# A change to a kernel

A Trainium2 kernel in Tile. Each change is traced through the code before it is run; then its result is given, and at the end why.

## The inputs

From the reference program:

~~~python
kernel_name = 'mk_seq_postln_d2_jaxref_r8_0ca6f2'
~~~

The reference program's inputs, by name, type and shape:

~~~text
L0_attn_x: float32 [8, 512, 128]
L0_attn_W_qkv: float32 [384, 128]
L0_attn_b_qkv: float32 [384]
L0_attn_W_out: float32 [128, 128]
L0_attn_b_out: float32 [128]
L0_ffn_w_gate: float32 [352, 128]
L0_ffn_w_up: float32 [352, 128]
L0_ffn_w_down: float32 [128, 352]
L1_attn_W_qkv: float32 [384, 128]
L1_attn_b_qkv: float32 [384]
L1_attn_W_proj: float32 [128, 128]
L1_attn_b_proj: float32 [128]
L1_ffn_wqkv: float32 [2, 128, 1536]
L1_ffn_q_scale: float32 [2, 64]
L1_ffn_k_scale: float32 [2, 64]
L1_ffn_wo: float32 [2, 512, 128]
L1_ffn_ln_g: float32 [2, 128]
L1_ffn_ln_b: float32 [2, 128]
L1_ffn_w1: float32 [2, 128, 682]
L1_ffn_b1: float32 [2, 682]
L1_ffn_w2: float32 [2, 341, 128]
L1_ffn_b2: float32 [2, 128]
~~~

## The kernel

This version passes the check below.

~~~python
from contextlib import ExitStack
import numpy as np
import concourse.bass as bass
import concourse.tile as tile
from concourse import mybir
from concourse._compat import with_exitstack
F32 = mybir.dt.float32
F32R = mybir.dt.float32r
BF16 = mybir.dt.bfloat16
I32 = mybir.dt.int32
AF = mybir.ActivationFunctionType
ALU = mybir.AluOpType
AX = mybir.AxisListType
PSUM = bass.MemoryType.PSUM
P = 128
B, S, D = 8, 512, 128
NT = S // P
G = 4
LN_EPS = 1e-5
C_ID, C_TRI, C_SEL, C_MASK0, C_MASK, C_ROT = 0, 128, 256, 512, 640, 768
C_ALL = C_ROT + 4 * NT * 64
W_Q, W_K, W_V, W_O, W_ALL = 0, 128, 256, 384, 512
NI = 352
F_ALL = 2 * 3 * P + NI
I_CH = [(0, 128), (128, 128), (256, 96)]
HID = 341
H_CH = [(0, 128), (128, 128), (256, 85)]
HEADS, DH, INNER = 8, 64, 512
@with_exitstack
def body(ctx, tc, x, consts, rows, wa0, wa1, acols, bo, wf, wqkv, wo, w1, w2, cols, b2r, qs, ks, out):
    nc = tc.nc
    outer = ctx.enter_context(tc.tile_pool(name="outer", bufs=1))
    xn = outer.tile([P, B * NT, D], F32, name="xn")
    xs = outer.tile([P, B * NT, D], F32, name="xs")
    cst = outer.tile([P, C_ROT], F32, name="cst")
    acol = outer.tile([P, 2, 4], F32, name="acol")
    rowq = outer.tile([16, S], F32R, name="rowq")
    rowk = outer.tile([17, S], F32R, name="rowk")
    sel = outer.tile([P, 2 * P], BF16, name="sel")
    tri = outer.tile([P, P], BF16, name="tri")
    wa = [outer.tile([P, W_ALL], F32, name=f"wa{i}") for i in range(2)]
    wqkv_s = outer.tile([P, 2, 3 * INNER], F32, name="wqkv_s")
    wo_s = outer.tile([P, 2, 4, D], F32, name="wo_s")
    w1_s = outer.tile([P, 2, 2 * HID], F32, name="w1_s")
    w2_s = outer.tile([P, 2, 3, D], F32, name="w2_s")
    cols_s = outer.tile([P, 2, 8], F32, name="cols_s")
    stats = outer.tile([P, B * NT, 2], F32, name="stats")
    xv = x.rearrange("b (c p) d -> p b c d", p=P)
    nc.sync.dma_start(out=cst[:, 0:C_MASK0], in_=consts[:, 0:C_MASK0])
    nc.sync.dma_start(out=xn[:, 0:NT, :], in_=xv[:, 0])
    nc.scalar.dma_start(out=wa[0], in_=wa0)
    nc.scalar.dma_start(out=acol, in_=acols)
    half = outer.tile([P, NT], F32, name="half")
    nc.vector.memset(half, -0.5)
    ident = cst[:, C_ID : C_ID + P]
    nc.vector.tensor_copy(sel, cst[:, C_SEL : C_SEL + 2 * P])
    nc.vector.tensor_copy(tri, cst[:, C_TRI : C_TRI + P])
    with tc.tile_pool(name="rw", bufs=1) as once:
        raw = once.tile([17, 2, S], F32, name="raw")
        nc.scalar.dma_start(out=raw, in_=rows)
        nc.vector.tensor_copy(rowq, raw[0:16, 0, :])
        nc.vector.tensor_copy(rowk, raw[:, 1, :])
    held = lambda **k: tc.keep_in_program_order(nc.sync.dma_start(**k))
    def load_late():
        for b in range(1, B):
            held(out=xn[:, b * NT : (b + 1) * NT, :], in_=xv[:, b])
        held(out=cst[:, C_MASK0:C_ROT], in_=consts[:, C_MASK0:C_ROT])
        held(out=wa[1], in_=wa1)
        held(out=wqkv_s, in_=wqkv.rearrange("l p f -> p l f"))
        held(out=wo_s, in_=wo.rearrange("l (c p) d -> p l c d", p=P))
        held(out=w1_s, in_=w1.rearrange("l p f -> p l f"))
        held(out=w2_s, in_=w2.rearrange("l (c p) d -> p l c d", p=P))
        held(out=cols_s, in_=cols)
    def add_and_stats(pool, ps, base, b, c0, n):
        i0 = b * NT + c0
        nc.vector.tensor_tensor(xs[:, i0 : i0 + n, :], ps, base[:, i0 : i0 + n, :], ALU.add)
        bn = pool.tile([P, n, 6], F32, tag="bn", name="bn", bufs=2)
        for c in range(n):
            nc.vector.bn_stats(bn[:, c, :], xs[:, i0 + c, :])
        for c in range(n):
            nc.vector.bn_aggr(stats[:, i0 + c, :], bn[:, c, :])
    def layernorm(pool, b, on_act=False):
        r = pool.tile([P, NT], F32, tag="rstd", name="rstd", bufs=2)
        nc.gpsimd.tensor_scalar_add(r, stats[:, b * NT : (b + 1) * NT, 1], LN_EPS)
        nc.gpsimd.tensor_tensor(r, r, half, ALU.pow)
        if on_act:
            m = pool.tile([P, NT], F32, tag="mr", name="mr", bufs=2)
            nc.gpsimd.tensor_tensor(m, stats[:, b * NT : (b + 1) * NT, 0], r, ALU.mult)
            nc.gpsimd.tensor_scalar_mul(m, m, -1.0)
            for c in range(NT):
                i = b * NT + c
                nc.scalar.activation(xn[:, i, :], xs[:, i, :], AF.Identity, bias=m[:, c : c + 1], scale=r[:, c : c + 1])
            return
        for c in range(NT):
            i = b * NT + c
            nc.gpsimd.tensor_scalar(
                xn[:, i, :], xs[:, i, :], stats[:, i, 0:1], r[:, c : c + 1], ALU.subtract, ALU.mult
            )
    def attention(li, alibi, qs_, ks_, late=None):
        w, col = wa[li], acol[:, li]
        mm = lambda *a, **k: tc.keep_in_program_order(nc.tensor.matmul(*a, **k))
        tr = lambda *a, **k: tc.keep_in_program_order(nc.tensor.transpose(*a, **k))
        with ExitStack() as st:
            pool = lambda name, bufs, **k: st.enter_context(tc.tile_pool(name=f"{name}{li}", bufs=bufs, **k))
            const, work = pool("ac", 1), pool("aw", 2)
            dram = pool("ad", 2, space=bass.MemoryType.DRAM)
            p_s, p_t, p_av = pool("as", 2, space=PSUM), pool("at", 3, space=PSUM), pool("aav", 1, space=PSUM)
            bank = lambda name: p_t.tile([P, S], F32, tag="t", name=name)
            bvb = const.tile([P, P], F32, name="bvb")
            nc.vector.tensor_copy(bvb, col[:, 3:4].broadcast_to([P, P]))
            crow = const.tile([P, P], F32, name="crow")
            nc.scalar.dma_start(out=crow, in_=bo[li].partition_broadcast(P))
            qb = const.tile([P, 1], F32, name="qb")
            nc.vector.tensor_tensor(qb, col[:, 0:1], col[:, 1:2], ALU.mult)
            va = []
            for i in range(2):
                v = const.tile([P, NT, 16, 32], F32, name=f"va{i}")
                nc.gpsimd.memset(v, 0.0)
                nc.gpsimd.memset(v[:, :, :, 8:9], 1.0)
                va.append(v)
            def begin_x(b, h):
                ps = bank("xt_ps")
                for c in range(NT):
                    tr(ps[:, c * P : (c + 1) * P], xn[:, b * NT + c, :], ident)
                h["xT"] = work.tile([P, S], F32, tag="xT", name="xT", bufs=1)
                nc.scalar.copy(h["xT"], ps)
            def begin_qk(b, h, n):
                ps = bank("qk_ps")
                mm(ps, lhsT=w[:, n * P : (n + 1) * P], rhs=h["xT"], start=True, stop=True)
                t = work.tile([P, S], F32, tag=f"x{n}", name="x", bufs=1)
                if n == 0:
                    nc.scalar.activation(t, ps, AF.Identity, bias=qb, scale=col[:, 0:1])
                else:
                    nc.scalar.activation(t, ps, AF.Identity, bias=col[:, 2:3])
                parts = work.tile([P, 2, S], F32R, tag=f"hl{n}", name="parts", bufs=1)
                hi, lo = parts[:, 0, :], parts[:, 1, :]
                nc.gpsimd.tensor_copy(hi, t)
                nc.gpsimd.tensor_tensor(lo, t, hi.bitcast(F32), ALU.subtract)
                far = dram.tile([2, 2, 64, S], F32R, tag=f"far{n}", name="far")
                for j in range(2):
                    nc.sync.dma_start(
                        out=far[j].bitcast(F32).rearrange("a c t -> c a t"), in_=parts[64 * j : 64 * j + 64].bitcast(F32)
                    )
                h["far", n] = far
            def load_qk(b, h, n, part):
                dst, pp = (qs_, ks_)[n][b % 2], slice(4 * part, 4 * part + 4)
                for j in range(2):
                    both = h["far", n][j].bitcast(F32).rearrange("a (p d) t -> a d p t", d=8)
                    for r in range(4):
                        at = 64 * j + 8 * r
                        nc.sync.dma_start(
                            out=dst[at : at + 8, pp].bitcast(F32), in_=both[r // 2 if n == 0 else r % 2][:, pp]
                        )
            def begin_v(b, h):
                h["o"] = work.tile([P, NT, P], F32, tag="o", name="o", bufs=3)
                ps = bank("v_ps").rearrange("p (c d) -> p c d", c=NT)
                for c in range(NT):
                    mm(ps[:, c, :], lhsT=h["xT"][:, c * P : (c + 1) * P], rhs=w[:, W_V : W_V + P], start=True, stop=True)
                nc.scalar.copy(va[b % 2][:, :, :, 0:8], ps.rearrange("p c (h d) -> p c h d", d=8))
            def with_bias(b):
                for c in range(NT):
                    nc.gpsimd.tensor_tensor(xs[:, b * NT + c, :], xn[:, b * NT + c, :], crow, ALU.add)
            def corrected(ps, lo, at, stop):
                for a in range(2):
                    for j in range(2):
                        r = slice(64 * j, 64 * j + 64)
                        mm(
                            ps[j][:, lo + 64 * a : lo + 64 * a + 64], lhsT=sel[r, a * P : (a + 1) * P],
                            rhs=tri[r, at : at + 64], start=False, stop=stop and a == 1, skip_group_check=True,
                        )
            def step(u, i, v, k):
                if u:
                    blk, pp = i // 2, i % 2
                    p, lo = 2 * u["g"] + pp, (i // 2) * P
                    q, kk = qs_[u["b"] % 2], ks_[u["b"] % 2]
                    both = p_s.tile([P, 2, S], F32, tag="s", name="s_ps")
                    ps = [both[:, j, :] for j in range(2)]
                    for j in range(2):
                        r = slice(64 * j, 64 * j + 63)
                        mm(
                            ps[j], lhsT=q[r, p, lo : lo + P], rhs=kk[r, p, :], start=True, stop=not alibi,
                            skip_group_check=True,
                        )
                    if alibi:
                        corrected(ps, lo, 0, True)
                if v:
                    vp, vlo = 2 * v["g"] + k % 2, (k // 2) * P
                    q, kk = qs_[v["b"] % 2], ks_[v["b"] % 2]
                    ts = [bank("t_ps") for j in range(2)]
                    for j in range(2):
                        r = slice(64 * j, 64 * j + 64)
                        mm(
                            ts[j], lhsT=kk[r, vp, vlo : vlo + P], rhs=q[r, vp, :], start=True, stop=not alibi,
                            skip_group_check=True,
                        )
                if u:
                    if i == 0:
                        u["m"] = work.tile([P, 2, 2, NT], F32, tag="m", name="m")
                    nc.vector.tensor_reduce(u["m"][:, :, pp, blk], both, AX.X, ALU.max)
                if v:
                    if alibi:
                        corrected(ts, vlo, 64, True)
                    for j in range(2):
                        e = work.tile([P, S], F32, tag="e", name="e", bufs=13)
                        nc.scalar.activation(e, ts[j], AF.Exp, scale=float(SLOPES[2 * vp + j]) if alibi else 1.0)
                        v["e"].append(e)
            def shift(u):
                ps = bank("m_ps")[0:16, 0:P]
                tr(ps, u["m"].rearrange("p j a c -> p (j a c)"), ident)
                mt = work.tile([16, P], F32R, tag="mt", name="mt")
                nc.scalar.copy(mt, ps)
                q, g = qs_[u["b"] % 2], u["g"]
                for j in range(2):
                    at = 64 * j + 63
                    nc.gpsimd.dma_start(
                        out=q[at : at + 1, 2 * g : 2 * g + 2, :].bitcast(F32).rearrange("o a (c t) -> o (a c) t", t=P),
                        in_=mt[8 * j : 8 * j + 8, :].bitcast(F32),
                    )
            def values(u, blk):
                if blk == 0:
                    u["av"] = p_av.tile([P, S], F32, tag="av", name="av")
                for r in range(4):
                    mm(
                        u["av"][32 * r : 32 * r + 32, :], lhsT=va[u["b"] % 2][:, blk, 4 * u["g"] + r, :],
                        rhs=u["e"][4 * blk + r], start=(blk == 0), stop=(blk == NT - 1),
                    )
                if blk == NT - 1:
                    u["avs"] = work.tile([P, S], F32, tag="avs", name="avs")
                    nc.scalar.copy(u["avs"], u["av"])
            def divide(u):
                ps = bank("o_ps").rearrange("p (n r c) -> p n r c", n=NT, r=4)
                for c in range(NT):
                    tr(ps[:, c, :, :].rearrange("p r c -> p (r c)"), u["avs"][:, c * P : (c + 1) * P], ident)
                den = work.tile([P, NT, 4], F32, tag="den", name="den")
                nc.vector.reciprocal(den, ps[:, :, :, 8])
                g = u["g"]
                nc.vector.tensor_tensor(
                    u["h"]["o"][:, :, g * 32 : (g + 1) * 32].rearrange("p c (r d) -> p c r d", d=8),
                    ps[:, :, :, 0:8],
                    den.unsqueeze(3).broadcast_to([P, NT, 4, 8]),
                    ALU.mult,
                )
                u["e"] = u["av"] = u["avs"] = None
            def end_o(h):
                ps = bank("ot_ps")
                for c in range(NT):
                    tr(ps[:, c * P : (c + 1) * P], h["o"][:, c, :], ident)
                h["oT"] = work.tile([P, S], F32, tag="oT", name="oT", bufs=1)
                nc.scalar.copy(h["oT"], ps)
            def end_y(b, h):
                ps = bank("y_ps").rearrange("p (c d) -> p c d", c=NT)
                for c in range(NT):
                    mm(
                        ps[:, c, :], lhsT=h["oT"][:, c * P : (c + 1) * P], rhs=w[:, W_O : W_O + P], start=True, stop=True
                    )
                add_and_stats(work, ps, xs, b, 0, NT)
                layernorm(work, b)
            LAG, NU = 16, 2 * NT
            todo = {}
            later = lambda s, f, *a: todo.setdefault(s, []).append((f, a))
            batch, units = [{} for _ in range(B)], []
            for n in range(B * G):
                b, g = divmod(n, G)
                units.append({"b": b, "g": g, "h": batch[b], "e": []})
                s, z = n * NU, n * NU + LAG
                later(s + 9, shift, units[n])
                later(z + 12, divide, units[n])
                for blk in range(NT):
                    later(z + 2 * blk + 4, values, units[n], blk)
                if g == 0 and b + 1 < B:
                    early = max(s - 10, 1)
                    later(early, begin_x, b + 1, batch[b + 1])
                    later(early + 2, begin_qk, b + 1, batch[b + 1], 0)
                    later(early + 4, begin_qk, b + 1, batch[b + 1], 1)
                    for part in range(2):
                        for j in range(2):
                            later(s + 6 + 12 * part + 2 * j, load_qk, b + 1, batch[b + 1], j, part)
                    later(s + 20, begin_v, b + 1, batch[b + 1])
                    later(s + 20, with_bias, b + 1)
                if g == G - 1:
                    later(z + 15, end_o, batch[b])
                    later(z + 18, end_y, b, batch[b])
            begin_x(0, batch[0])
            begin_qk(0, batch[0], 0)
            begin_qk(0, batch[0], 1)
            for part in range(2):
                for j in range(2):
                    load_qk(0, batch[0], j, part)
            begin_v(0, batch[0])
            ps = bank("c_ps")[:, 0:P]
            mm(ps, lhsT=bvb, rhs=w[:, W_O : W_O + P], start=True, stop=True)
            nc.vector.tensor_tensor(crow, ps, crow, ALU.add)
            with_bias(0)
            if late:
                late()
            for s in range(B * G * NU + LAG + 20):
                n, i = divmod(s, NU)
                m, k = divmod(s - LAG, NU)
                step(units[n] if n < B * G else None, i, units[m] if 0 <= m < B * G else None, k)
                for f, a in todo.pop(s, []):
                    f(*a)
            assert not todo
    def ffn0():
        with ExitStack() as st:
            pool = lambda name, bufs, **k: st.enter_context(tc.tile_pool(name=f"f{name}", bufs=bufs, **k))
            const, work = pool("c", 1), pool("w", 2)
            p_g, p_t = pool("g", 2, space=PSUM), pool("t", 4, space=PSUM)
            def quantized(src, n, tag):
                nb = n // 16
                blocks = lambda t: t.rearrange("p (n k) -> p n k", k=16)
                over = lambda t: t.unsqueeze(2).broadcast_to([P, nb, 16])
                tile_ = lambda name, w: work.tile([P, w], F32, tag=f"{name}{tag}", name=name)
                sc, inv, y, m = tile_("sc", nb), tile_("inv", nb), tile_("y", n), tile_("m", n)
                nc.vector.tensor_reduce(sc, blocks(src), AX.X, ALU.max, apply_absolute_value=True)
                nc.vector.tensor_scalar(sc, sc, float(np.float32(1.0) / np.float32(6.0)), 1e-12, ALU.mult, ALU.max)
                nc.vector.reciprocal(inv, sc)
                nc.vector.tensor_scalar_mul(inv, inv, 1.0 - 2.0**-23)
                nc.gpsimd.tensor_tensor(blocks(y), blocks(src), over(inv), ALU.mult)
                nc.vector.tensor_single_scalar(m.bitcast(I32), y.bitcast(I32), 0x7F800000, ALU.bitwise_and)
                nc.vector.tensor_scalar(m, m, 1.0, 1.5 * 2.0**22, ALU.max, ALU.mult)
                nc.vector.tensor_tensor(y, y, m, ALU.add)
                nc.vector.tensor_tensor(y, y, m, ALU.subtract)
                nc.gpsimd.tensor_tensor(blocks(y), blocks(y), over(sc), ALU.mult)
                return y
            wgu = const.tile([P, 2, NI], F32, name="wgu")
            wd = const.tile([P, 3, D], F32, name="wd")
            wraw = const.tile([P, F_ALL], F32, name="wraw")
            nc.sync.dma_start(out=wraw, in_=wf)
            for j in range(2):
                wq = quantized(wraw[:, j * 3 * P : (j + 1) * 3 * P], 3 * P, "w")
                ps = p_t.tile([P, 3 * P], F32, tag="tr", name="w_ps")
                for c in range(3):
                    nc.tensor.transpose(ps[:, c * P : (c + 1) * P], wq[:, c * P : (c + 1) * P], ident)
                nc.scalar.copy(wgu[:, j, :], ps[:, 0:NI])
            wq = quantized(wraw[:, 6 * P : F_ALL], NI, "w")
            ps = p_t.tile([P, 3, P], F32, tag="tr", name="wd_ps")
            for c, (at, n) in enumerate(I_CH):
                nc.tensor.transpose(ps[0:n, c, :], wq[:, at : at + n], ident)
            for c, (at, n) in enumerate(I_CH):
                nc.scalar.copy(wd[0:n, c, :], ps[0:n, c, :])
            def begin(b):
                return quantized(xn[:, b * NT : (b + 1) * NT, :].rearrange("p c d -> p (c d)"), S, "x")
            def gated(b, xq):
                ps = p_t.tile([P, S], F32, tag="tr", name="xq_ps")
                for c in range(NT):
                    nc.tensor.transpose(ps[:, c * P : (c + 1) * P], xq[:, c * P : (c + 1) * P], ident)
                xqT = work.tile([P, S], F32, tag="xqT", name="xqT")
                nc.scalar.copy(xqT, ps)
                hq = []
                for half in range(2):
                    h = work.tile([P, 2, NI], F32, tag="h", name="h")
                    for t in range(2):
                        c = 2 * half + t
                        gp = p_g.tile([P, NI], F32, tag="g", name="gp")
                        up = p_g.tile([P, NI], F32, tag="u", name="up")
                        for j, ps in enumerate((gp, up)):
                            nc.tensor.matmul(
                                ps, lhsT=xqT[:, c * P : (c + 1) * P], rhs=wgu[:, j, :], start=True, stop=True
                            )
                        si = work.tile([P, NI], F32, tag="si", name="si")
                        nc.scalar.activation(si, gp, AF.Silu)
                        nc.vector.tensor_tensor(h[:, t, :], up, si, ALU.mult)
                    hq.append(quantized(h.rearrange("p t i -> p (t i)"), 2 * NI, "h"))
                return hq
            def down(b, hq):
                for half in range(2):
                    hT = work.tile([P, 3, 2, P], F32, tag="hT", name="hT")
                    for c, (at, n) in enumerate(I_CH):
                        ps = p_t.tile([P, 2, P], F32, tag="tr", name="hq_ps")
                        for t in range(2):
                            nc.tensor.transpose(ps[0:n, t, :], hq[half][:, t * NI + at : t * NI + at + n], ident)
                        nc.scalar.copy(hT[0:n, c], ps[0:n])
                    yp = p_t.tile([P, 2, D], F32, tag="tr", name="yp")
                    for t in range(2):
                        for c, (at, n) in enumerate(I_CH):
                            nc.tensor.matmul(
                                yp[:, t, :], lhsT=hT[0:n, c, t, :], rhs=wd[0:n, c, :], start=(c == 0), stop=(c == 2)
                            )
                    add_and_stats(work, yp, xn, b, 2 * half, 2)
                layernorm(work, b, on_act=True)
            xq = begin(0)
            before = None
            for b in range(B):
                hq = gated(b, xq)
                if b + 1 < B:
                    xq = begin(b + 1)
                if before:
                    down(*before)
                before = (b, hq)
            down(*before)
    def ffn1():
        mm = lambda *a, **k: tc.keep_in_program_order(nc.tensor.matmul(*a, **k))
        tr = lambda *a, **k: tc.keep_in_program_order(nc.tensor.transpose(*a, **k))
        act = lambda *a, **k: tc.keep_in_program_order(nc.scalar.activation(*a, **k))
        copy = lambda *a: tc.keep_in_program_order(nc.scalar.copy(*a))
        with ExitStack() as st:
            pool = lambda name, bufs, **k: st.enter_context(tc.tile_pool(name=f"l{name}", bufs=bufs, **k))
            const = pool("c", 1)
            p_qk, p_s, p_b = pool("q", 1, space=PSUM), pool("s", 1, space=PSUM), pool("b", 4, space=PSUM)
            bank = lambda name: p_b.tile([P, S], F32, tag="b", name=name)
            tiles = lambda t: t.rearrange("p (c d) -> p c d", c=NT)
            heads = lambda t: t.rearrange("p (h d) -> p h d", h=HEADS)
            PAD, K = 64, 2 * B
            tab = const.tile([P, 2, 2, 2, NT, DH], F32, name="tab")
            identb = const.tile([P, P], BF16, name="identb")
            nc.vector.tensor_copy(identb, ident)
            mask = const.tile([P, 2, 4, P], BF16, name="mask")
            for i, at in enumerate((C_MASK0, C_MASK)):
                nc.vector.tensor_copy(mask[:, i], cst[:, at : at + P].unsqueeze(1).broadcast_to([P, 4, P]))
            b2 = const.tile([P, 2, D], F32, name="b2")
            for l in range(2):
                nc.sync.dma_start(out=b2[:, l, :], in_=b2r[l].partition_broadcast(P))
            kTs = []
            for i in range(2):
                t = const.tile([P, 4, PAD + S], F32, name=f"kT{i}")
                nc.gpsimd.memset(t[:, :, 0:PAD], 0.0)
                kTs.append(t)
            with tc.tile_pool(name="lr", bufs=1) as once:
                rot = once.tile([P, 4, NT, DH], F32, name="rot")
                nc.sync.dma_start(out=rot.rearrange("p a c d -> p (a c d)"), in_=consts[:, C_ROT:C_ALL])
                sc = once.tile([P, 2, 2, DH], F32, name="sc")
                for l in range(2):
                    nc.sync.dma_start(out=sc[:, l, 0, :], in_=qs[l].partition_broadcast(P))
                    nc.sync.dma_start(out=sc[:, l, 1, :], in_=ks[l].partition_broadcast(P))
                for l in range(2):
                    for n in range(2):
                        s = lambda a, z: sc[:, l, n, a:z].unsqueeze(1).broadcast_to([P, NT, z - a])
                        for k, a, z, by in ((0, 0, 64, (0, 64)), (1, 0, 32, (32, 64)), (1, 32, 64, (0, 32))):
                            nc.gpsimd.tensor_tensor(
                                tab[:, l, n, k, :, a:z], rot[:, 2 * n + k, :, a:z], s(*by), ALU.mult
                            )
            ps = bank("b1_ps")
            for l in range(2):
                for j in range(2):
                    for c, (at, n) in enumerate(H_CH):
                        i = 6 * l + 3 * j + c
                        w = w1_s[:, l, j * HID + at : j * HID + at + n]
                        mm(ps[0:n, i : i + 1], lhsT=w, rhs=cols_s[:, l, 7:8], start=True, stop=True)
                        nc.vector.tensor_tensor(
                            cols_s[0:n, l, 3 * j + c : 3 * j + c + 1], ps[0:n, i : i + 1],
                            cols_s[0:n, l, 3 * j + c : 3 * j + c + 1], ALU.add,
                        )
            for l in range(2):
                nc.gpsimd.tensor_scalar_mul(w1_s[:, l, :], w1_s[:, l, :], cols_s[:, l, 6:7])
            work = pool("w", 2)
            item = [{} for _ in range(K)]
            chunk = [{} for _ in range(NT * K)]
            def shifted(src, name):
                h = work.tile([P, NT, D], F32, tag=name, name=name, bufs=1)
                nc.gpsimd.memset(h[0:1, 0, 64:128], 0.0)
                for at, n in ((0, 112), (112, 15)):
                    nc.sync.dma_start(out=h[at + 1 : at + 1 + n, :, 64:128], in_=src[at : at + n, :, 64:128])
                nc.sync.dma_start(out=h[0:1, 1:NT, 64:128], in_=src[P - 1 : P, 0 : NT - 1, 64:128])
                nc.sync.dma_start(out=h[:, :, 0:64], in_=src[:, :, 0:64])
                return h
            def transposed(src, name, bufs):
                ps = bank(name)
                for c in range(NT):
                    tr(ps[:, c * P : (c + 1) * P], src[:, c, :], ident)
                t = work.tile([P, S], F32, tag=name, name=name, bufs=bufs)
                copy(t, ps)
                return t
            def rows_of(k):
                return slice((k % B) * NT, (k % B + 1) * NT)
            def proj(k, c, h):
                l = k // B
                if c == 0:
                    item[k]["ss"] = work.tile([P, NT, 2 * HEADS], F32, tag="ss", name="ss")
                ps = p_qk.tile([P, 2, INNER], F32, tag="qk", name="qk_ps")
                for n in range(2):
                    mm(
                        ps[:, n, :], lhsT=item[k]["hT"][:, c * P : (c + 1) * P],
                        rhs=wqkv_s[:, l, n * INNER : (n + 1) * INNER], start=True, stop=True,
                    )
                sq = work.tile([P, 2 * INNER], F32, tag="sq", name="sq", bufs=1)
                act(sq, ps.rearrange("p n f -> p (n f)"), AF.Square)
                r = work.tile([P, 2, INNER], F32, tag="r", name="r", bufs=6)
                t2 = work.tile([P, 2, INNER], F32, tag="t2", name="t2")
                for n in range(2):
                    cos, sin = (tab[:, l, n, i, c, :] for i in range(2))
                    nc.vector.tensor_tensor(
                        heads(r[:, n]), heads(ps[:, n]), cos.unsqueeze(1).broadcast_to([P, HEADS, DH]), ALU.mult
                    )
                    for a in (0, 32):
                        nc.vector.tensor_tensor(
                            heads(t2[:, n])[:, :, a : a + 32], heads(ps[:, n])[:, :, 32 - a : 64 - a],
                            sin[:, a : a + 32].unsqueeze(1).broadcast_to([P, HEADS, 32]), ALU.mult,
                        )
                nc.vector.tensor_reduce(
                    item[k]["ss"][:, c, :], sq.rearrange("p (h d) -> p h d", d=DH), AX.X, ALU.add
                )
                nc.gpsimd.tensor_tensor(r, r, t2, ALU.add)
                h["r"] = r
                if c == NT - 1:
                    inverse_root(k)
            def inverse_root(k):
                ss = item[k]["ss"].rearrange("p c h -> p (c h)")
                y, t = (work.tile([P, NT * 2 * HEADS], F32, tag=n, name=n) for n in ("nrm", "nt"))
                nc.vector.tensor_scalar_max(ss, ss, 1e-24)
                nc.vector.tensor_single_scalar(y.bitcast(I32), ss.bitcast(I32), 1, ALU.logical_shift_right)
                nc.vector.tensor_single_scalar(y.bitcast(I32), y.bitcast(I32), 0x7FFFFFFF, ALU.bitwise_xor)
                nc.vector.tensor_scalar_mul(y, y, 1.8352575e-20)
                for i in range(3):
                    nc.vector.scalar_tensor_tensor(t, ss, -0.5, y, ALU.mult, ALU.mult)
                    nc.vector.tensor_tensor(t, t, y, ALU.mult)
                    nc.vector.scalar_tensor_tensor(y, t, 1.5, y, ALU.add, ALU.mult)
                item[k]["nrm"] = y.rearrange("p (c n h) -> p c n h", c=NT, n=2)
            def k_norm(k, c, h):
                r = h["r"]
                nc.gpsimd.tensor_tensor(
                    heads(r[:, 1]), heads(r[:, 1]), item[k]["nrm"][:, c, 1, :].unsqueeze(2).broadcast_to([P, HEADS, DH]),
                    ALU.mult,
                )
            def operands(k, c, h):
                r = h.pop("r")
                h["qT"] = work.tile([P, 4, P], F32, tag="qT", name="qT")
                for n, dst in ((0, h["qT"]), (1, kTs[k % 2][:, :, PAD + c * P : PAD + (c + 1) * P])):
                    ps = tiles(bank("t_ps"))
                    for i in range(4):
                        tr(ps[:, i, :], r[:, n, i * P : (i + 1) * P], ident)
                    copy(dst, ps)
            def scores(k, c, h):
                kT, qT = kTs[k % 2], h.pop("qT")
                sp = [p_s.tile([P, 4, P], F32, tag=f"s{s}", name="sp") for s in range(2)]
                for s in range(2):
                    mm(sp[s], lhsT=identb, rhs=mask[:, min(c, 1)], start=True, stop=False, skip_group_check=True)
                for pr in range(4):
                    for s in range(2):
                        r = slice(64 * s, 64 * s + 64)
                        for w in range(2):
                            at = c * P + 64 * w
                            mm(
                                sp[s][64 * w : 64 * w + 64, pr, :], lhsT=qT[r, pr, 64 * w : 64 * w + 64],
                                rhs=kT[r, pr, at : at + P], start=False, stop=pr == 3 and w == 1, skip_group_check=True,
                            )
                m = work.tile([P, 2, 4], F32, tag="m", name="m")
                for s in range(2):
                    nc.vector.tensor_reduce(m[:, s, :], sp[s], AX.X, ALU.max)
                nq = item[k]["nrm"][:, c, 0, :].rearrange("p (r s) -> p s r", s=2)
                nc.vector.scalar_tensor_tensor(m, m, -1.0, nq, ALU.mult, ALU.mult)
                v_of(k, c, h)
                pw = work.tile([P, 2, 4, P], F32, tag="pw", name="pw", bufs=3)
                den = work.tile([P, 2, 4], F32, tag="den", name="den")
                for s in range(2):
                    for pr in range(4):
                        act(
                            pw[:, s, pr, :], sp[s][:, pr, :], AF.Exp, bias=m[:, s, pr : pr + 1],
                            scale=nq[:, s, pr : pr + 1], accum_out=den[:, s, pr : pr + 1],
                        )
                nc.vector.reciprocal(den, den)
                nc.gpsimd.tensor_tensor(
                    pw.rearrange("p s r k -> p (s r) k"), pw.rearrange("p s r k -> p (s r) k"),
                    den.rearrange("p s r -> p (s r)").unsqueeze(2).broadcast_to([P, HEADS, P]), ALU.mult,
                )
                h["pw"] = pw
            def v_of(k, c, h):
                ps = bank("v_ps")
                mm(
                    ps, lhsT=item[k]["hT"][:, c * P : (c + 1) * P],
                    rhs=wqkv_s[:, k // B, 2 * INNER : 3 * INNER], start=True, stop=True,
                )
                v = work.tile([P, INNER], F32, tag="v", name="v", bufs=4)
                even = work.tile([P, INNER], F32, tag="ve", name="ve", bufs=4)
                copy(v, ps)
                if c == 0:
                    nc.gpsimd.memset(even[0:64], 0.0)
                else:
                    nc.sync.dma_start(out=even[0:64], in_=item[k]["v"][64:128])
                nc.sync.dma_start(out=even[64:128], in_=v[0:64])
                item[k]["v"] = v
                h["v"] = (even, v)
            def weights_T(k, c, h):
                pw = h.pop("pw")
                h["pT"] = work.tile([P, 2, 4, P], F32, tag="pT", name="pT")
                for s in range(2):
                    ps = tiles(bank("p_ps"))
                    for pr in range(4):
                        tr(ps[:, pr, :], pw[:, s, pr, :], ident)
                    nc.vector.tensor_copy(h["pT"][:, s], ps)
            def values(k, c, h):
                v, pT = h.pop("v"), h.pop("pT")
                ps = tiles(bank("o_ps"))
                for pr in range(4):
                    for w in range(2):
                        for s in range(2):
                            n = 2 * pr + s
                            mm(
                                ps[64 * s : 64 * s + 64, pr, 64 * w : 64 * w + 64],
                                lhsT=v[w][:, n * DH : (n + 1) * DH], rhs=pT[:, s, pr, 64 * w : 64 * w + 64],
                                start=True, stop=True,
                            )
                h["oT"] = work.tile([P, 4, P], F32, tag="oT", name="oT")
                nc.vector.tensor_copy(h["oT"], ps)
            def sums(j, z):
                ps, adds = bank("y_ps"), []
                if 0 <= j < LAST:
                    (k, c), oT = divmod(j, NT), chunk[j].pop("oT")
                    for i in range(4):
                        mm(ps[:, 0:D], lhsT=oT[:, i, :], rhs=wo_s[:, k // B, i, :], start=(i == 0), stop=(i == 3))
                    adds.append((ps[:, 0:D], (k % B) * NT + c, xs if k >= B else xn))
                if 0 <= z < LAST:
                    (k, c), u = divmod(z, NT), item[z // NT]["u"]
                    for i, (at, n) in enumerate(H_CH):
                        mm(
                            ps[:, D : 2 * D], lhsT=u[0:n, i, c * P : (c + 1) * P], rhs=w2_s[0:n, k // B, i, :],
                            start=(i == 0), stop=(i == 2),
                        )
                    adds.append((ps[:, D : 2 * D], (k % B) * NT + c, xs))
                for y, i, to in adds:
                    nc.vector.tensor_tensor(xs[:, i, :], y, to[:, i, :], ALU.add)
                if z >= B * NT and z % NT == NT - 1:
                    finished(z // NT - B)
            def normed(k):
                l, h = k // B, shifted(xs[:, rows_of(k), :], "hn")
                x = xs[:, rows_of(k), :]
                st_ = work.tile([P, NT, 2], F32, tag="st", name="st")
                bn = work.tile([P, NT, 6], F32, tag="bnh", name="bnh")
                for c in range(NT):
                    nc.vector.bn_stats(bn[:, c, :], h[:, c, :])
                for c in range(NT):
                    nc.vector.bn_aggr(st_[:, c, :], bn[:, c, :])
                r = work.tile([P, NT], F32, tag="rh", name="rh")
                nc.gpsimd.tensor_scalar_add(r, st_[:, :, 1], LN_EPS)
                nc.gpsimd.tensor_tensor(r, r, half, ALU.pow)
                for c in range(NT):
                    nc.gpsimd.tensor_scalar(
                        h[:, c, :], h[:, c, :], st_[:, c, 0:1], r[:, c : c + 1], ALU.subtract, ALU.mult
                    )
                nc.gpsimd.tensor_tensor(x, x, b2[:, l, :].unsqueeze(1).broadcast_to([P, NT, D]), ALU.add)
                if l:
                    nc.gpsimd.tensor_tensor(x, x, xn[:, rows_of(k), :], ALU.add)
                item[k]["hn"] = h
            def normed_T(k):
                item[k]["nT"] = transposed(item[k].pop("hn"), "nT", 1)
            def geglu(k):
                l, nT = k // B, item[k]["nT"]
                u = work.tile([P, 3, S], F32, tag="u", name="u", bufs=1)
                for c, (at, n) in enumerate(H_CH):
                    gp, ap = bank("gp"), bank("ap")
                    for ps, o in ((gp, HID), (ap, 0)):
                        mm(ps[0:n], lhsT=w1_s[:, l, o + at : o + at + n], rhs=nT, start=True, stop=True)
                    act(u[0:n, c, :], gp[0:n], AF.Gelu, bias=cols_s[0:n, l, 3 + c : 4 + c])
                    nc.vector.scalar_tensor_tensor(
                        u[0:n, c, :], ap[0:n], cols_s[0:n, l, c : c + 1], u[0:n, c, :], ALU.add, ALU.mult
                    )
                item[k]["u"] = u
            def finished(b):
                bn = work.tile([P, NT, 6], F32, tag="bnf", name="bnf")
                for c in range(NT):
                    nc.vector.bn_stats(bn[:, c, :], xs[:, b * NT + c, :])
                for c in range(NT):
                    nc.vector.bn_aggr(stats[:, b * NT + c, :], bn[:, c, :])
                layernorm(work, b)
                nc.sync.dma_start(out=ov[:, b], in_=xn[:, b * NT : (b + 1) * NT, :])
            ov = out.rearrange("b (c p) d -> p b c d", p=P)
            def load(k):
                item[k]["h"] = shifted((xs if k >= B else xn)[:, rows_of(k), :], "hq")
            def load_T(k):
                item[k]["hT"] = transposed(item[k].pop("h"), "hT", 3)
            LAST = NT * K
            def at_(j, f):
                if 0 <= j < LAST:
                    f(*divmod(j, NT), chunk[j])
            load(0)
            load_T(0)
            for t in range(LAST + 15):
                k, c = divmod(t, NT)
                if c == 1 and k + 1 < K:
                    load(k + 1)
                at_(t - 5, operands)
                at_(t - 4, k_norm)
                at_(t - 7, weights_T)
                at_(t, proj)
                if c == 1 and 0 <= k - 3 < K:
                    normed_T(k - 3)
                at_(t - 5, scores)
                sums(t - 8, t - 15)
                at_(t - 7, values)
                if c == 3:
                    if k + 1 < K:
                        load_T(k + 1)
                    if 0 <= k - 2 < K:
                        normed(k - 2)
                if c == 2 and 0 <= k - 3 < K:
                    geglu(k - 3)
    with tc.tile_pool(name="ops", bufs=1) as ops:
        qs_, ks_ = ([ops.tile([P, 8, S], F32R, name=f"{n}{i}") for i in range(2)] for n in "qk")
        for i in range(2):
            nc.vector.memset(qs_[i].bitcast(F32), 0.0)
            nc.gpsimd.memset(ks_[i].bitcast(F32), 0.0)
        def constant_rows(i, start):
            for j in range(2):
                for t, at, src in ((ks_[i], 63, rowk[16:17]), (qs_[i], 32, rowq), (ks_[i], 32, rowk[0:16])):
                    n = src.shape[0]
                    start(
                        out=t[64 * j + at : 64 * j + at + n].bitcast(F32),
                        in_=src.bitcast(F32).unsqueeze(1).broadcast_to([n, 8, S]),
                    )
        def first_late():
            constant_rows(1, held)
            load_late()
        constant_rows(0, nc.sync.dma_start)
        attention(0, True, qs_, ks_, first_late)
        for i in range(2):
            for j in range(2):
                nc.gpsimd.memset(ks_[i][64 * j + 32 : 64 * j + 48].bitcast(F32), 0.0)
        ffn0()
        attention(1, False, qs_, ks_)
    ffn1()
SLOPES = np.power(np.float32(2.0), np.float32(8.0) * np.arange(0, -16, -1, dtype=np.float32) / np.float32(16)).astype(
    np.float32
)
def _constants():
    p, f = np.arange(P)[:, None], np.arange(P)[None, :]
    c = np.zeros((P, C_ALL), np.float32)
    c[:, C_ID : C_ID + P] = p == f
    i = p % 64
    c[:, C_TRI : C_TRI + 64] = -2.0 * np.maximum(f[:, 0:64] - i, 0)
    c[:, C_TRI + 64 : C_TRI + P] = -2.0 * np.maximum(i - f[:, 0:64], 0)
    for a in range(2):
        c[:, C_SEL + a * P : C_SEL + (a + 1) * P] = f == 64 * a + i
    seen = (f >= i) & (f <= i + 64)
    c[:, C_MASK : C_MASK + P] = np.where(seen, 0.0, -1e30)
    c[:, C_MASK0 : C_MASK0 + P] = np.where(seen & ((p >= 64) | (f >= 64)), 0.0, -1e30)
    half = np.arange(0, DH, 2, dtype=np.float32)
    inv_freq = np.float32(1.0) / np.float32(10000.0) ** (half / np.float32(DH))
    t = np.arange(S, dtype=np.float32)
    freqs = (t[:, None] * inv_freq[None, :]).astype(np.float64)
    base = (half + np.float32(0.4 * DH)) / np.float32(1.4 * DH)
    power = (t - S // 2) / np.float32(32.0)
    scale = base.astype(np.float64)[None, :] ** power.astype(np.float64)[:, None]
    cos, sin = np.cos(freqs), np.sin(freqs)
    for n, sc in enumerate((8.0 * scale, 1.0 / scale)):
        for k, (a, z) in enumerate(((cos, cos), (-sin, sin))):
            tab = np.concatenate([a * sc, z * sc], 1).reshape(NT, P, DH).transpose(1, 0, 2)
            at = C_ROT + (2 * n + k) * NT * DH
            c[:, at : at + NT * DH] = tab.reshape(P, NT * DH)
    at, blk = np.arange(S) - S // 2, np.arange(S) // 64
    rows = np.zeros((17, 2, S), np.float32)
    for n in range(8):
        sign = np.where(blk <= n, 1.0, -1.0)
        rows[n, 0], rows[8 + n, 0] = blk == n, (blk == n) * at
        rows[n, 1], rows[8 + n, 1] = sign * at, -sign
    rows[16, 1] = -1.0
    return c, rows
def _attention_layout(w_qkv, b_qkv, w_out):
    order = np.arange(P).reshape(8, 2, 8).transpose(1, 0, 2).reshape(-1)
    w = np.zeros((P, W_ALL), np.float32)
    w[:, W_Q : W_Q + P] = w_qkv[0:P][order].T
    w[:, W_K : W_K + P] = w_qkv[P : 2 * P][order].T
    w[:, W_V : W_V + P] = w_qkv[2 * P :].T
    w[:, W_O : W_O + P] = w_out.T
    c = np.zeros((P, 4), np.float32)
    c[:, 1], c[:, 2], c[:, 3] = b_qkv[0:P][order], b_qkv[P : 2 * P][order], b_qkv[2 * P :]
    return w, c, order // 8
def kernel(**inputs):
    import concourse.bacc as _bacc
    from concourse.bass_utils import run_bass_kernel_spmd as _run
    a = {k: np.ascontiguousarray(v) for k, v in inputs.items()}
    consts, dist = _constants()
    wa, acols = [], []
    for l, out_w in ((0, "L0_attn_W_out"), (1, "L1_attn_W_proj")):
        w, c, head = _attention_layout(a[f"L{l}_attn_W_qkv"], a[f"L{l}_attn_b_qkv"], a[out_w])
        c[:, 0] = 8.0**-0.5 / (SLOPES[head] if l == 0 else 1.0)
        wa.append(w)
        acols.append(c)
    wf = np.zeros((P, F_ALL), np.float32)
    for n, name in enumerate(("L0_ffn_w_gate", "L0_ffn_w_up")):
        for c, (at, rows) in enumerate(I_CH):
            wf[0:rows, (3 * n + c) * P : (3 * n + c + 1) * P] = a[name][at : at + rows]
    wf[:, 6 * P :] = a["L0_ffn_w_down"]
    w2 = np.zeros((2, 3 * P, D), np.float32)
    w2[:, 0:HID] = a["L1_ffn_w2"]
    cols = np.zeros((P, 2, 8), np.float32)
    for half in range(2):
        for c, (at, n) in enumerate(H_CH):
            cols[0:n, :, 3 * half + c] = a["L1_ffn_b1"][:, half * HID + at : half * HID + at + n].T
    for n, name in enumerate(("L1_ffn_ln_g", "L1_ffn_ln_b")):
        cols[:, :, 6 + n] = a[name].T
    given = {
        "x": a["L0_attn_x"], "consts": consts, "rows": dist, "wa0": wa[0], "wa1": wa[1],
        "acols": np.stack(acols, 1), "bo": np.stack([a["L0_attn_b_out"], a["L1_attn_b_proj"]]),
        "wf": wf, "wqkv": a["L1_ffn_wqkv"], "wo": a["L1_ffn_wo"], "w1": a["L1_ffn_w1"], "w2": w2,
        "cols": cols, "b2r": a["L1_ffn_b2"], "qs": a["L1_ffn_q_scale"], "ks": a["L1_ffn_k_scale"],
    }
    given = {f"in_{k}": np.ascontiguousarray(v) for k, v in given.items()}
    nc = _bacc.Bacc("TRN2", target_bir_lowering=False, num_devices=1)
    args = [nc.dram_tensor(k, v.shape, mybir.dt.from_np(v.dtype), kind="ExternalInput").ap() for k, v in given.items()]
    args.append(nc.dram_tensor("out", (B, S, D), F32, kind="ExternalOutput").ap())
    with tile.TileContext(nc) as tc:
        body(tc, *args)
    r = _run(nc, [given], core_ids=[0])
    return r.results[0]["out"]
~~~

## The check

Each version is built for the chip and then run in the instruction-level simulator with its race detector on. The run must end, and the outputs must be finite and agree with the reference within bounds. A version can fail by a data race, a semaphore race, a deadlock, NaN or inf, wrong values, a read of memory that it has not written, or a refusal by the build. The simulator fills memory that was never written with NaN and refuses most reads of bytes that still belong to an earlier tile. Tile gives a tile its slot at its first write; tiles of one tag take their slots in the order in which the code first writes them, while other ready work may be reordered; a deadlock over slots is found when the kernel is built.

## Change 1, to the kernel above

~~~diff
--- before.py
+++ after.py
@@ -216,15 +216,16 @@
                         out=q[at : at + 1, 2 * g : 2 * g + 2, :].bitcast(F32).rearrange("o a (c t) -> o (a c) t", t=P),
                         in_=mt[8 * j : 8 * j + 8, :].bitcast(F32),
                     )
-            def values(u, blk):
-                if blk == 0:
+            def values(u, blk, part):
+                if blk == 0 and part == 0:
                     u["av"] = p_av.tile([P, S], F32, tag="av", name="av")
+                at = slice(part * S // 2, (part + 1) * S // 2)
                 for r in range(4):
                     mm(
-                        u["av"][32 * r : 32 * r + 32, :], lhsT=va[u["b"] % 2][:, blk, 4 * u["g"] + r, :],
-                        rhs=u["e"][4 * blk + r], start=(blk == 0), stop=(blk == NT - 1),
-                    )
-                if blk == NT - 1:
+                        u["av"][32 * r : 32 * r + 32, at], lhsT=va[u["b"] % 2][:, blk, 4 * u["g"] + r, :],
+                        rhs=u["e"][4 * blk + r][:, at], start=(blk == 0 and part == 0), stop=(blk == NT - 1), skip_group_check=True,
+                    )
+                if blk == NT - 1 and part == 1:
                     u["avs"] = work.tile([P, S], F32, tag="avs", name="avs")
                     nc.scalar.copy(u["avs"], u["av"])
             def divide(u):
@@ -266,7 +267,8 @@
                 later(s + 9, shift, units[n])
                 later(z + 12, divide, units[n])
                 for blk in range(NT):
-                    later(z + 2 * blk + 4, values, units[n], blk)
+                    for part in range(2):
+                        later(z + 2 * blk + 3 + part, values, units[n], blk, part)
                 if g == 0 and b + 1 < B:
                     early = max(s - 10, 1)
                     later(early, begin_x, b + 1, batch[b + 1])
@@ -634,7 +636,7 @@
                 item[k]["nT"] = transposed(item[k].pop("hn"), "nT", 1)
             def geglu(k):
                 l, nT = k // B, item[k]["nT"]
-                u = work.tile([P, 3, S], F32, tag="u", name="u", bufs=1)
+                u = work.tile([P, 3, S], F32, tag="u", name="u", bufs=2)
                 for c, (at, n) in enumerate(H_CH):
                     gp, ap = bank("gp"), bank("ap")
                     for ps, o in ((gp, HID), (ap, 0)):
@@ -673,16 +675,15 @@
                 at_(t, proj)
                 if c == 1 and 0 <= k - 3 < K:
                     normed_T(k - 3)
+                if c == 2 and 0 <= k - 3 < K:
+                    geglu(k - 3)
+                if c == 3 and k + 1 < K:
+                    load_T(k + 1)
                 at_(t - 5, scores)
                 sums(t - 8, t - 15)
                 at_(t - 7, values)
-                if c == 3:
-                    if k + 1 < K:
-                        load_T(k + 1)
-                    if 0 <= k - 2 < K:
-                        normed(k - 2)
-                if c == 2 and 0 <= k - 3 < K:
-                    geglu(k - 3)
+                if c == 3 and 0 <= k - 2 < K:
+                    normed(k - 2)
     with tc.tile_pool(name="ops", bufs=1) as ops:
         qs_, ks_ = ([ops.tile([P, 8, S], F32R, name=f"{n}{i}") for i in range(2)] for n in "qk")
         for i in range(2):
~~~

### Trace

1. The hunks, in order.
- `values` in `attention` is split into two column halves `at`; it touches PSUM tile `av` (pool `p_av`, one slot), `va`, the `e` tiles and `avs`. `start` is now set only for `blk == 0 and part == 0`, and `skip_group_check=True` is added.
- The schedule of `values` moves from `z + 2 * blk + 4` to `z + 2 * blk + 3 + part`.
- Tag `u` in `ffn1` goes from one slot to two.
- In the `ffn1` loop, `geglu(k - 3)` and `load_T(k + 1)` move ahead of `scores`, `sums` and `values`; tags `u`, `nT`, `hT`, `hq`, `b` are touched. `normed` stays last.

2. Accumulation in `av`. The tile is [128, 512] fp32, 2048 bytes per partition, one bank. `at` is 0:256 for part 0 and 256:512 for part 1. Each `r` writes partitions 32r to 32r+32, one quadrant. Does part 1 of `blk` 0, with `start=False`, add onto stale data? The Trainium skill, "PSUM — Partial Sum Buffer", states that a first matmul clears the written-bits of the whole bank on the quadrants it writes, and that a later matmul without the flag overwrites where the bit is clear.
- `blk` 0, part 0: four matmuls with `start=True`, each clearing its own quadrant over all 512 columns and setting columns 0:256. The clear by r = 1 leaves quadrant 0 alone.
- `blk` 0, part 1: bits clear on 256:512, so it overwrites and sets them.
- `blk` 1 to 3: both halves have bits set and add.
`mm` wraps each in `keep_in_program_order`, and that page says matmuls start and complete in program order. All 32 partitions of each quadrant are written because `lhsT` has 32 columns. Both halves end with four terms each.

3. The copy out. `nc.scalar.copy(u["avs"], u["av"])` follows `blk` 3, part 1, at step z+10, the same step as before; `divide` at z+12 finds `avs`. `stop=True` on part 0 of `blk` 3 changes no bit. The next unit has z' = z+8 and first writes `av` at z'+3 = z+11, after the copy at z+10 in program order, so the single slot is released by an earlier instruction. No cycle forms.

4. Are the `e` tiles there in time? `step` appends two tiles at each of z+0 to z+7. Block `blk` needs `e[4*blk .. 4*blk+3]`, made at z+2blk and z+2blk+1. Part 0 runs at z+2blk+3: `blk` 0 at z+3, `blk` 3 at z+9 with `e[12..15]` made by z+7. All exist.

5. Slots of `e`, `bufs=13`. The last reader of a block is part 1 at z+2blk+4, as before. With z = 0, tile number 13 (counting from 0) is written in step 6 and needs tile 0, released at step 4. Tile 14 at step 7 needs one of block 0, also free. Tile 17 at step 8 needs tile 4 of block 1, read last at step 6. At most ten tiles are live. `va[b % 2]` is last read at the same step as before, and its first read at z+3 lies long after `begin_v`.

6. `geglu` ahead of `sums`. At t = 4k+2, `geglu(k - 3)` allocates `u` for item k-3. `sums(t - 8, t - 15)` in that trip has z = 4k-13 = 4(k-4)+3 and reads `item[k-4]["u"]`. With one slot this order would block; `bufs=2` gives the new tile a second slot. Item 0: `geglu(0)` at t = 14, read at t = 15 to 18. `geglu(1)` at t = 18 takes slot two. `geglu(2)` at t = 22 needs slot one, last read at t = 18. Last: `geglu(15)` at t = 74, read at t = 75 to 78, and the loop ends at 78. `nT` comes from `normed_T(k - 3)` at c = 1, one trip earlier. The six `bank` requests of `geglu` rotate through four slots, each released by the reads of its earlier tile, such as the `act` and `scalar_tensor_tensor` of an earlier chunk.

7. `load_T(k + 1)` ahead of `scores`. At t = 4k+3, `scores` handles chunk 4k-2, item k-1, and `v_of` reads `hT` of k-1. Live are k-1, k and k+1: three slots, and `transposed(..., "hT", 3)` gives three. Item k-2 was last read at t = 4k. `item[k+1]["h"]` was loaded at t = 4k+1 into its own tile, so moving past `sums` changes no data.

8. Space for the second `u` slot: 3 × 512 × 4 = 6144 bytes per partition. The sum for `ffn1`, in bytes per partition:
- `outer`: xn 16384, xs 16384, cst 3072, acol 32, rowq 2048, rowk 2048, sel 512, tri 256, wa 4096, wqkv_s 12288, wo_s 4096, w1_s 5456, w2_s 3072, cols_s 64, stats 256, half 16: 70080.
- `const`: tab 8192, identb 256, mask 2048, b2 1024, kTs 2 × 9216: 29952.
- `work`, large: hq, hn, nT 6144; hT 6144; sq 4096; r 24576; t2 8192; qT 4096; pw 12288; v 8192; ve 8192; pT 8192; oT 4096; u 12288: 106496.
- `work`, small, two slots each: ss, nrm, nt 1536; m, den, st 192; bnh, bnf 384; rh, rstd 32 each raw, 64 to 128: about 2200.
The total is about 208,750, with some tens of bytes more for padding. The Trainium skill, "SBUF — State Buffer", gives 224 KiB active less 16 KiB of descriptor scratch, about 208 KiB or 212,992 bytes. About 4,200 bytes remain. `rot` and `sc` live in `lr`, closed before `work = pool("w", 2)`, and `ops` is closed before `ffn1()`. The exact limit of the allocator is not in the printed lines. PSUM use is unchanged.

9. Operands. The `rhs` slices are unit-stride fp32 [128, 256] in SBUF; the outputs start at byte 0 or 1024 of one bank, on partitions 0, 32, 64, 96. All four matmuls use the full 128 rows, so no two row tiles share the bank.

10. Weighing. No fault was followed to a failure. The riskiest new access is the part 1 matmul of `blk` 0 with `start=False`; it is closed by `start=(blk == 0 and part == 0)` on each quadrant one step earlier, held in order by `mm`. The slot cycle on `u` is closed by `bufs=2`. The remaining risk is the narrow SBUF margin, which would show as a refusal. The version should pass.

Verdict before the run: it passes the check (chance of passing: 80 in 100).

### Result

The version passed the check. It also gave the right result on a Trainium2 chip.

## Why change 1 passed

A near version produced NaN or inf:

~~~text
NonfiniteError: den_781 has 264 nonfinite elements, 1.611328125%
~~~

From that version to this one:

~~~diff
--- before.py
+++ after.py
@@ -224,5 +224,5 @@
                     mm(
                         u["av"][32 * r : 32 * r + 32, at], lhsT=va[u["b"] % 2][:, blk, 4 * u["g"] + r, :],
-                        rhs=u["e"][4 * blk + r][:, at], start=(blk == 0), stop=(blk == NT - 1), skip_group_check=True,
+                        rhs=u["e"][4 * blk + r][:, at], start=(blk == 0 and part == 0), stop=(blk == NT - 1), skip_group_check=True,
                     )
                 if blk == NT - 1 and part == 1:
~~~

The change could most easily have broken in `av`, one 2048-byte bank that now holds two accumulations: columns 0:256 and 256:512 of the same quadrants. The rule comes from the Trainium skill, "PSUM — Partial Sum Buffer". A first matmul clears the written-bits of the whole bank on its quadrants, and a matmul without the flag overwrites where the bit is clear. With `start=(blk == 0 and part == 0)` each quadrant is cleared once. Part 1 of `blk` 0 then overwrites on clear bits, and blocks 1 to 3 add in both halves.

The near version had `start=(blk == 0)`. Part 1 cleared the bits that part 0 had set, so `blk` 1 overwrote columns 0:256 and the keys of block 0 were lost. That loss includes the sum formed by the ones in `v[:, :, :, 8:9]`. For early queries under the steepest `SLOPES`, only distant keys remain, so that sum likely fell to zero or near it, and `nc.vector.reciprocal(den, ps[:, :, :, 8])` gave inf. The message's 264 at 1.611328125% is a share of 16384, the size of `broadcast_to([P, NT, 4, 8])`, so likely 33 entries of `den`. The near version on a chip: not run.

The trace in hindsight. Step 2 decided the case: it followed the written-bits per quadrant through both halves of `blk` 0 and named the `start` condition that the near version lacks. The items of step 8 add up to 208,704 bytes against about 208 KiB. That step rested on an allocator limit that is not printed, and the successful build settles that the second `u` slot fits. The remark in step 6 that one slot "would block" is not run.

To carry over. When an accumulating matmul output is split by columns inside one PSUM bank and the parts are interleaved, check that `start=True` falls only on the first matmul issued per bank and quadrant; a second one clears the bits of the other part's partial sum.
